# A change to a kernel

A Trainium2 kernel in raw Bass. Each change is traced through the code before it is run; then its result is given, and at the end why.

## The inputs

From the reference program:

~~~python
kernel_name = 'mk_xattn_ffn_d1_seqx_r2_f4ff48'
~~~

The reference program's inputs, by name, type and shape:

~~~text
x: float32 [2, 1024, 512]
ctx_768: float32 [2, 2048, 384]
L0_xattn_ln1_g: float32 [512]
L0_xattn_ln1_b: float32 [512]
L0_xattn_ln2_g: float32 [384]
L0_xattn_ln2_b: float32 [384]
L0_xattn_Wq: float32 [512, 512]
L0_xattn_bq: float32 [512]
L0_xattn_Wk: float32 [384, 512]
L0_xattn_bk: float32 [512]
L0_xattn_Wv: float32 [384, 512]
L0_xattn_bv: float32 [512]
L0_xattn_Wo: float32 [512, 512]
L0_xattn_bo: float32 [512]
L0_ffn_q_node_w: float32 [15, 512]
L0_ffn_q_node_b: float32 [15]
L0_ffn_q_w1: float32 [16, 512, 64]
L0_ffn_q_b1: float32 [16, 64]
L0_ffn_q_w2: float32 [16, 64, 512]
L0_ffn_q_b2: float32 [16, 512]
L0_ffn_k_node_w: float32 [15, 512]
L0_ffn_k_node_b: float32 [15]
L0_ffn_k_w1: float32 [16, 512, 64]
L0_ffn_k_b1: float32 [16, 64]
L0_ffn_k_w2: float32 [16, 64, 512]
L0_ffn_k_b2: float32 [16, 512]
L0_ffn_v_node_w: float32 [15, 512]
L0_ffn_v_node_b: float32 [15]
L0_ffn_v_w1: float32 [16, 512, 64]
L0_ffn_v_b1: float32 [16, 64]
L0_ffn_v_w2: float32 [16, 64, 512]
L0_ffn_v_b2: float32 [16, 512]
~~~

## The kernel

This version passes the check below. Parts that the changes do not touch are left out, as marked.

~~~python
from contextlib import ExitStack
import numpy as np
import concourse.bass as bass
from concourse import mybir
F32 = mybir.dt.float32
F32R = mybir.dt.float32r
F16 = mybir.dt.float16
I32 = mybir.dt.int32
ALU = mybir.AluOpType
ACT = mybir.ActivationFunctionType
AX = mybir.AxisListType
ds = bass.ds
P = 128
BANK = 512
EPS = 1e-5
def build(nc, x, ctx, ln1_g, ln1_b, ln2_g, ln2_b, Wq, bq, Wk, bk, Wv, bv, Wo, bo, trees, out):
    B, SQ, D = x.shape
    SC, DC = ctx.shape[1:]
    E = Wq.shape[1]
    KD, KC, KE = D // P, DC // P, E // P
    TQ, TC = SQ // P, SC // P
    NT = B * TQ
    NODES, _ = trees[0]["node_w"].shape
    LEAVES, _, HID = trees[0]["w1"].shape
    F = len(trees)
    SLOT_TILES = NT + LEAVES - 1
    HI_PAD = 32
# ... lines 28 to 31 left out
    SBANKS = SC // BANK
    KBANKS = SQ // BANK
    x_rows = x.rearrange("b s d -> (b s) d")
# ... lines 35 to 41 left out
    def sb(name, shape, dt=F32):
        return scope.enter_context(nc.sbuf_tensor(name, shape, dt))
    def sem(name):
        return top.enter_context(nc.semaphore(name))
    with top:
        pS = top.enter_context(nc.psum_tensor("pS", [P, 4 * BANK], F32))
        pT = [top.enter_context(nc.psum_tensor(f"pT{i}", [P, BANK], F32)) for i in range(2)]
        pZ = top.enter_context(nc.psum_tensor("pZ", [P, BANK], F32))
        pE = top.enter_context(nc.psum_tensor("pE", [P, BANK], F32))
        def bank(i):
            return pS[:, i * BANK:(i + 1) * BANK]
        ident = sb("ident", [P, P])
# ... lines 54 to 63 left out
        ctx_lo = sb("ctx_lo", [P, TC, DC], F32R)
        M_hi = sb("M_hi", [P, KD, DC], F32R)
        M_lo = sb("M_lo", [P, KD, DC], F32R)
        N_hi = sb("N_hi", [P, KC, D], F32R)
        N_lo = sb("N_lo", [P, KC, D], F32R)
        vectors = ((ln1_g, KD), (ln1_b, KD), (ln2_g, KC), (ln2_b, KC), (bq, KE), (bv, KE))
        NV = sum(k for _, k in vectors)
# ... lines 71 to 77 stand in the diff
        c_raw = [sb(f"c_raw{i}", [P, DC]) for i in range(4)]
        c_stats = [sb(f"c_stats{i}", [P, 6]) for i in range(2)]
        c_moments = [sb(f"c_moments{i}", [P, 2]) for i in range(2)]
        c_mean = sb("c_mean", [P, B * TC])
        c_var = sb("c_var", [P, B * TC])
        c_rstd = sb("c_rstd", [P, B * TC])
        x_raw = sb("x_raw", [P, D])
# ... lines 85 to 89 left out
        minus_half = sb("minus_half", [P, B * TC])
        scope = fold_scope = ExitStack()
        wq_raw = sb("wq_raw", [P, KD, E])
        wk_raw = sb("wk_raw", [P, KC, E])
        wv_raw = sb("wv_raw", [P, KC, E])
        wo_raw = sb("wo_raw", [P, KE, D])
        wqT = sb("wqT", [P, KE, D])
# ... lines 97 to 104 stand in the diff
        scope = cross_scope
# ... lines 106 to 112 stand in the diff
        PT_lo = sb("PT_lo", [P, TC * P], F32R)
        probs = sb("probs", [P, SC])
# ... lines 115 to 118 left out
        z_tile = sb("z_tile", [P, DC])
# ... lines 120 to 158 left out
        FT = F * NT
# ... lines 160 to 163 left out
        before = sb("before", [P, P], F16)
# ... lines 165 to 173 left out
        part = sb("part", [P, 2 * FT])
# ... lines 175 to 186 left out
        kT_hi, kT_lo, v_hi, v_lo = [None] * B, [None] * B, [None] * B, [None] * B
# ... lines 188 to 201 left out
        k_rows = sb("k_rows", [P, D])
# ... lines 203 to 218 left out
        cols_in = sem("cols_in")
# ... lines 220 to 229 left out
        M_full_ready = sem("M_full_ready")
        M_gained = sem("M_gained")
        M_hi_ready = sem("M_hi_ready")
        M_ready = sem("M_ready")
# ... lines 234 to 240 stand in the diff
        c_in1 = sem("c_in1")
        c_in2 = sem("c_in2")
# ... lines 243 to 246 left out
        c_var_step = sem("c_var_step")
        c_rooted = sem("c_rooted")
# ... lines 249 to 257 left out
        x_in = sem("x_in")
        x_norm_step = sem("x_norm_step")
        x_normed = sem("x_normed")
        x_turned = sem("x_turned")
# ... lines 262 to 268 stand in the diff
        raw_max_ready = sem("raw_max_ready")
        max_ready = sem("max_ready")
# ... lines 271 to 273 left out
        PT_ready = sem("PT_ready")
# ... lines 275 to 335 left out
        k_in = sem("k_in")
        v_in = sem("v_in")
        sk_turned = sem("sk_turned")
        kT_hi_ready = sem("kT_hi_ready")
        kT_ready = sem("kT_ready")
# ... lines 341 to 346 left out
        sq_ready = sem("sq_ready")
# ... lines 348 to 360 left out
        def split_product(pe, dst, left, right, first=True, last=True):
            pe.matmul(dst, left[0], right[0], start=first, stop=False)
            pe.matmul(dst, left[0], right[1], start=False, stop=False)
            return pe.matmul(dst, left[1], right[0], start=False, stop=last)
        def at_least(engine, semaphore, value):
            if not (isinstance(value, int) and value <= 0):
                engine.wait_ge(semaphore, value)
# ... lines 368 to 417 left out
        def _(sp):
            blocks = "(k p) n -> p k n"
            sp.dma_start(wq_raw[:, :, :], Wq.rearrange(blocks, p=P)).then_inc(wq_in, 16)
            sp.dma_start(wk_raw[:, :, :], Wk.rearrange(blocks, p=P)).then_inc(wk_in, 16)
            row = 0
            for src, k in vectors:
# ... lines 424 to 429 stand in the diff
                sp.dma_start(node_bias[:, own], tree["node_b"].rearrange("(a n) -> a n", a=1).broadcast_to([P, NODES])
                             ).then_inc(node_in, 16)
            sp.dma_start(wv_raw[:, :, :], Wv.rearrange(blocks, p=P)).then_inc(wv_in, 16)
            sp.dma_start(wo_raw[:, :, :], Wo.rearrange(blocks, p=P)).then_inc(wo_in, 16)
            c_in = [c_in0, c_in1, c_in2, c_in3]
            def context_load(t, slot):
                sp.dma_start(c_raw[slot][:, :], ctx_rows[ds(t * P, P), :]).then_inc(c_in[slot], 16)
            for slot in range(4):
                context_load(slot, slot)
            with sp.Fori(1, B * TC // 4) as i:
                for slot in range(4):
                    sp.wait_ge(c_stats_ready, i * 4 + (slot - 3))
                    context_load(i * 4 + slot, slot)
            def context_first(b):
                for slot in range(4):
                    if b:
                        sp.wait_ge(c_normed, b * TC + slot - 3)
                    else:
                        sp.wait_ge(c_stats_ready, B * TC + slot - 3)
                    context_load(b * TC + slot, slot)
            def context_rest(b):
                with sp.Fori(1, TC // 4) as i:
                    for slot in range(4):
                        sp.wait_ge(c_normed, i * 4 + (b * TC + slot - 3))
                        context_load(i * 4 + (b * TC + slot), slot)
            def query_load(n):
                at_least(sp, x_normed, n)
                sp.dma_start(x_raw[:, :], x_rows[ds(n * P, P), :]).then_inc(x_in, 16)
            def cross_rows(n, query_ahead, beside=None):
                if query_ahead:
                    query_load(n + 3)
                sp.dma_start(x_res[:, :], x_rows[ds(n * P, P), :]).then_inc(res_in, 16)
                if beside:
                    beside()
                sp.wait_ge(mid_ready, n + 1)
                sp.dma_start(mid_rows[ds(n * P, P), :], x_mid[:, :]).then_inc(mid_stored, 16)
                sp.wait_ge(mid_normed, n + 1)
                sp.dma_start(norm_rows[ds(n * P, P), :], x_norm[:, :]).then_inc(norm_stored, 16)
            query_load(0)
            context_first(0)
            context_rest(0)
            query_load(1)
            query_load(2)
            sp.wait_ge(M_ready, 1)
# ... lines 474 to 476 left out
            with sp.Fori(0, TQ - 1) as n:
# ... lines 478 to 502 left out
            def leaf_w2(f, l, n):
                src = trees[f]["w2"][ds(l, n), :, :].rearrange("l h n -> h l n")
                for dst in (w2_wide[f % 2][0:HID], w2_wide[f % 2][HID:P], w2_once[f % 2][0:HID]):
                    sp.dma_start(dst[:, ds(l, n), :], src).then_inc(w2_in, 16)
# ... lines 507 to 525 left out
            for f in range(F):
                n0 = SLOT_TILES * f
                def store(j, slot):
                    sp.wait_ge(y_ready, j + (n0 + 1))
                    sp.dma_start(slot_rows[f][ds(j * P, P), :], y_slot[slot][:, :]).then_inc(y_stored[slot], 16)
# ... lines 531 to 544 left out
            with sp.Fori(0, NT) as n:
                sp.dma_start(mid_tile[:, :], mid_rows[ds(n * P, P), :]).then_inc(mid_in, 16)
                sp.wait_ge(out_ready, n + 1)
                sp.dma_start(out_rows[ds(n * P, P), :], out_tile[:, :]).then_inc(out_stored, 16)
# ... lines 549 to 552 left out
        def _(pe):
            pe.wait_ge(ident_ready, 1)
            def turn_weights(raw, kin, dst_bank):
                for e in range(KE):
                    for k in range(kin):
                        last = pe.transpose(dst_bank(e)[:, k * P:(k + 1) * P], raw[:, k, e * P:(e + 1) * P], ident[:, :])
# ... lines 559 to 565 stand in the diff
            turn_weights(wk_raw, KC, lambda e: (pT[0], pT[1], pZ, pE)[e])
            pe.wait_ge(wv_in, 16)
            pe.wait_ge(wqT_ready, KE)
            turn_weights(wv_raw, KC, bank)
            pe.wait_ge(wkT_ready, KE)
# ... lines 571 to 576 left out
            for k in range(KD):
                if k == 3:
                    pe.wait_ge(M_full_ready, 1)
                for e in range(KE):
                    last = pe.matmul(m_bank[k][:, 0:DC], wqT[:, e, k * P:(k + 1) * P], wkT[:, e, :],
                                     start=e == 0, stop=e == KE - 1)
                last.then_inc(M_filled, 1)
            pe.wait_ge(wvT_ready, KE)
            pe.wait_ge(wo_in, 16)
            for c in range(KC):
# ... lines 587 to 605 stand in the diff
                    pe.wait_ge(N_ready, 1)
                    pe.wait_ge(bias_ready, 1)
                def turn(t, slot):
                    pe.wait_ge(c_normed, t + (TC * b + 1))
                    at_least(pe, cT_lo_ready, t + (TC * b - 3))
                    for k in range(KC):
                        last = pe.transpose(bank(slot)[:, k * P:(k + 1) * P], c_norm[slot][:, k * P:(k + 1) * P], ident[:, :])
# ... lines 613 to 618 stand in the diff
            def turn_x(n):
                pe.wait_ge(x_normed, n + 1)
                for k in range(KD):
                    last = pe.transpose(pT[0][:, k * P:(k + 1) * P], x_hat[:, k * P:(k + 1) * P], ident[:, :])
# ... lines 623 to 635 stand in the diff
                    pe.wait_ge(exp_ready, n + 1)
# ... lines 637 to 645 stand in the diff
                    last.then_inc(probs_turned, 1)
                def score(n, j):
                    if j == 0:
                        pe.wait_ge(q_ready, n + 1)
                    for c in range(KC):
                        last = split_product(pe, bank(j), (q_hi[:, c, :], q_lo[:, c, :]),
# ... lines 652 to 655 left out
                def weigh(n, part, parts=4):
                    if part == 0:
                        pe.wait_ge(PT_ready, n * SBANKS + SBANKS)
# ... lines 659 to 670 left out
                def project_out(e):
                    pe.wait_ge(zT_lo_ready, e + 1)
                    for c in range(KC):
                        cols = slice(c * P, (c + 1) * P)
# ... lines 675 to 688 left out
                def step(n, front, back, tail, ahead=True):
                    for j in range(SBANKS):
                        if back:
                            turn_probs(n - 1, j)
                        if tail and j == 3:
                            project_out(n - 2)
                        if front:
# ... lines 696 to 712 stand in the diff
                with pe.Fori(n0 + 1 if b else 2, n0 + TQ - 1) as n:
                    step(n, True, True, True)
                step(n0 + TQ - 1, True, True, True, ahead=n0 + TQ < NT)
                step(n0 + TQ, False, True, True, ahead=False)
                if n0 + TQ == NT:
                    step(NT + 1, False, False, True, ahead=False)
            turn_x(0)
# ... lines 720 to 726 stand in the diff
            def turn_b1(f):
                pe.wait_ge(b1_in, 32 * (f + 1))
                pe.transpose(pE[:, 0:LEAVES], b1_rows[:, :], ident[0:LEAVES, 0:LEAVES]).then_inc(b1_turned, 1)
# ... lines 730 to 744 left out
            for f in range(F):
                pe.wait_ge(split_ready, f + 1)
                for t in range(NT):
                    last = pe.matmul((pT[1], pZ, pT[0])[f][:, 0:HI_PAD], lo_hot[:, f * NT + t, :],
                                     hi_tok[:, f * NT + t, :], start=t == 0, stop=t == NT - 1)
# ... lines 750 to 755 stand in the diff
                if f:
                    turn_b1(f)
                def turn_rows(j, q):
                    pe.wait_ge(slot_in[q], (j + (n0 + 4 - q)) * 4)
                    at_least(pe, slotT_ready, j + (n0 - 1))
                    for k in range(KD):
                        last = pe.transpose(bank(q % 2)[:, k * P:(k + 1) * P], x_slot[q][:, k * P:(k + 1) * P], ident[:, :])
# ... lines 763 to 779 left out
                def step(m, q):
# ... lines 781 to 788 left out
                        pe.wait_ge(hT_ones, 2)
# ... lines 790 to 802 stand in the diff
                for k in range(KD):
                    last = pe.transpose(pE[:, k * P:(k + 1) * P], q_rows[:, k * P:(k + 1) * P], ident[:, :])
                last.then_inc(sq_turned, 1)
# ... lines 806 to 812 left out
            def sscore(n, j, b):
                if j == 0:
                    pe.wait_ge(sq_ready, n + 1)
                for k in range(KD):
                    cols = slice(k * P, (k + 1) * P)
# ... lines 818 to 831 left out
            def step(n, front, back, key):
                if isinstance(n, int) and n in (0, TQ):
                    pe.wait_ge(kT_ready, n + TQ)
                    pe.wait_ge(v_ready, n + TQ)
                for j in range(KBANKS):
                    if back is not None:
# ... lines 838 to 854 stand in the diff
            pe.wait_ge(sq_ready, 1)
            self_steps(pe, step)
        @block.scalar
        def _(act):
            for e in range(KE):
                act.wait_ge(wT_filled, e + 1)
                nc.scalar.copy(wqT[:, e, :], bank(e)).then_inc(wqT_ready, 1)
            for e in range(KE):
                act.wait_ge(wT_filled, 2 * KE + e + 1)
                nc.scalar.copy(wvT[:, e, :], bank(e)[:, 0:DC]).then_inc(wvT_ready, 1)
            m_bank = (pT[0], pT[1], pZ, pT[0])
            for k in range(KD):
                act.wait_ge(M_filled, k + 1)
                nc.scalar.copy(M_full[:, k, :], m_bank[k][:, 0:DC]).then_inc(M_full_ready, 1)
            for c in range(KC):
                act.wait_ge(N_filled, c + 1)
# ... lines 871 to 877 stand in the diff
                    act.wait_ge(c_normed, t + (TC * b + 1))
                    nc.scalar.copy(ctx_hi[:, ds(t, 1), :], c_norm[slot][:, :]).then_inc(c_hi_ready, 1)
                def turned_high(t, slot):
                    act.wait_ge(c_turned, t + (TC * b + 1))
                    nc.scalar.copy(ctxT_hi[:, :, ds(t * P, P)], bank(slot)[:, 0:DC].rearrange("p (k n) -> p k n", k=KC)
                                   ).then_inc(cT_hi_ready, 1)
                high(0, 0)
# ... lines 885 to 890 stand in the diff
                        turned_high(i * 4 + (slot - 1), (slot - 1) % 4)
                turned_high(TC - 1, 3)
            def x_high(n):
                act.wait_ge(x_turned, n + 1)
# ... lines 895 to 903 stand in the diff
                    act.wait_ge(probs_turned, n * SBANKS + (j + 1))
                    if j == 0:
                        at_least(act, z_filled, n)
                    nc.scalar.copy(PT_hi[:, j * BANK:(j + 1) * BANK], pT[j % 2][:, :]).then_inc(PT_hi_ready, 1)
                def exp(n):
                    act.wait_ge(max_ready, n + 1)
                    at_least(act, probs_turned, n * SBANKS)
                    nc.scalar.activation(probs[:, :], pS[:, 0:SC], ACT.Exp, bias=neg_max[:, 0:1], scale=CROSS_SCALE,
                                         accum_out=row_sum[:, ds(n, 1)]).then_inc(exp_ready, 1)
                def z_hi(e):
                    act.wait_ge(zT_ready, (e + 1) * KC)
                    nc.scalar.copy(zT_hi[:, :], zT[:, :]).then_inc(zT_hi_ready, 1)
                def norm_T(e):
                    act.wait_ge(n_turned, e + 1)
                    nc.scalar.copy(x_normT[:, :], pE[:, :]).then_inc(nT_ready, 1)
# ... lines 919 to 935 left out
                with act.Fori(n0 + 1 if b else 2, n0 + TQ - 1) as n:
                    step(n, True, True, True)
                step(n0 + TQ - 1, True, True, True, ahead=n0 + TQ < NT)
                step(n0 + TQ, False, True, True, ahead=False)
                if n0 + TQ == NT:
                    step(NT + 1, False, False, True, ahead=False)
# ... lines 942 to 950 stand in the diff
                nc.scalar.copy(b2_hi[:, :], b2_raw[:, :]).then_inc(b2_hi_ready, 1)
            def w2_high(f, l, i):
                landed = W2_IN if isinstance(i, int) and i == 0 else i * W2_IN
                act.wait_ge(w2_in, landed + w2_in_before(f))
                nc.scalar.copy(w2_hi[f % 2][:, ds(l, 1), :], w2_wide[f % 2][:, ds(l, 1), :]).then_inc(w2_hi_ready, 1)
# ... lines 956 to 962 stand in the diff
            b2_high(0)
            act.wait_ge(w2_wide_in, 32)
            for l in range(0, LEAVES, 4):
                nc.scalar.copy(w2_hi[0][:, l:l + 4, :], w2_wide[0][:, l:l + 4, :]).then_inc(w2_hi_ready, 4)
            for f in range(F):
                n0 = SLOT_TILES * f
                def take_w1(j, q):
# ... lines 970 to 972 left out
                    nc.scalar.copy(w1_leaf[q][:, :], w1[f % 2][:, ds(leaf, 1), :]).then_inc(w1_leaf_ready, 1)
                def rows_T(j, q):
                    act.wait_ge(slot_turned, j + (n0 + 1))
                    at_least(act, h_filled, j + (n0 - 1))
                    nc.scalar.copy(x_slotT[q][:, :], bank(q)).then_inc(slotT_ready, 1)
                def hidden_one(j, q):
# ... lines 979 to 982 left out
                    nc.scalar.copy(hT_one[q][0:HID, :], hidden_T[q][:, :]).then_inc(hT_one_ready, 1)
# ... lines 984 to 999 left out
            def query(n):
                act.wait_ge(sq_turned, n + 1)
                at_least(act, s_scored, n)
                nc.scalar.copy(sq_hi[:, :], pE[:, :]).then_inc(sq_hi_ready, 1)
            def sprobs_hi(n, j):
# ... lines 1005 to 1007 left out
                nc.scalar.copy(sPT_hi[:, j * BANK:(j + 1) * BANK], pT[j % 2][:, :]).then_inc(sPT_hi_ready, 1)
            def sexp(n):
                act.wait_ge(s_max_ready, n + 1)
                at_least(act, s_turned, n * KBANKS)
                nc.scalar.activation(sprobs[:, :], pS[:, 0:SQ], ACT.Exp, bias=sneg_max[:, 0:1], scale=SELF_SCALE,
                                     accum_out=srow_sum[:, ds(n, 1)]).then_inc(s_exp_ready, 1)
            def step(n, front, back, key):
# ... lines 1015 to 1021 left out
                if key:
# ... lines 1023 to 1025 left out
        @block.vector
        def _(dve):
# ... lines 1028 to 1036 stand in the diff
            dve.wait_ge(node_filled, 1)
            nc.vector.tensor_copy(nodeT[:, :, :].rearrange("p k n -> p (k n)"), pE[:, 0:KD * F * NODES]).then_inc(nodeT_ready, 1)
# ... lines 1039 to 1047 left out
            def context_keep(t, slot):
                dve.wait_ge(c_moments_ready, t + 1)
                nc.vector.tensor_copy(c_mean[:, ds(t, 1)], c_moments[slot % 2][:, 0:1]).then_inc(c_var_step, 1)
                nc.vector.tensor_scalar(c_var[:, ds(t, 1)], c_moments[slot % 2][:, 1:2], EPS, None, ALU.add).then_inc(c_var_step, 1)
            def context_measure(t, slot):
                edge = isinstance(t, int)
                if not edge or t < B * TC:
                    context_stats(t, slot)
                if not edge or 1 <= t <= B * TC:
                    context_moments(t - 1, (slot - 1) % 4)
                if not edge or t >= 2:
# ... lines 1059 to 1072 stand in the diff
            def x_apply(n):
                dve.wait_ge(x_rooted, n + 1)
                at_least(dve, x_turned, n)
                nc.vector.tensor_scalar(x_hat[:, :], x_raw[:, :], x_moments[:, 0:1], x_rstd[:, 0:1],
                                        ALU.subtract, ALU.mult).then_inc(x_normed, 1)
            def x_low(n):
                dve.wait_ge(xT_hi_ready, n + 1)
# ... lines 1080 to 1094 stand in the diff
            for c in range(KC):
                dve.wait_ge(N_hi_ready, c + 1)
# ... lines 1097 to 1109 stand in the diff
                    at_least(dve, c_hi_ready, t + (n0 - 3))
                    at_least(dve, c_lo_ready, t + (n0 - 3))
                    at_least(dve, c_turned, t + (n0 - 3))
                    nc.vector.tensor_scalar(c_norm[slot][:, :], c_raw[slot][:, :], c_mean[:, ds(t + n0, 1)],
                                            c_rstd[:, ds(t + n0, 1)], ALU.subtract, ALU.mult).then_inc(c_normed, 1)
                def low(t, slot):
# ... lines 1116 to 1127 stand in the diff
                        low(i * 4 + (slot - 2), (slot - 2) % 4)
                low(TC - 2, 2)
                low(TC - 1, 3)
            def cross(b):
                n0 = b * TQ
                def probs_lo(n, j):
                    dve.wait_ge(PT_hi_ready, n * SBANKS + (j + 1))
                    cols = slice(j * BANK, (j + 1) * BANK)
                    nc.vector.tensor_tensor(PT_lo[:, cols], pT[j % 2][:, :], PT_hi[:, cols].bitcast(F32), ALU.subtract
                                            ).then_inc(PT_ready, 1)
                def row_max(n):
# ... lines 1139 to 1141 left out
                    nc.vector.tensor_scalar(neg_max[:, :], raw_max[:, :], -CROSS_SCALE, None, ALU.mult).then_inc(max_ready, 1)
                def normalise(n):
                    dve.wait_ge(exp_ready, n + 1)
                    nc.vector.reciprocal(inv_sum[:, :], row_sum[:, ds(n, 1)]).then_inc(inv_ready, 1)
# ... lines 1146 to 1148 left out
                    nc.vector.tensor_scalar(z_tile[:, :], pZ[:, 0:DC], inv_sum[:, 0:1], None, ALU.mult).then_inc(z_ready, 1)
                def affine(e):
                    dve.wait_ge(z_turned, e + 1)
                    at_least(dve, zT_lo_ready, e)
                    for c in range(KC):
                        cols = slice(c * P, (c + 1) * P)
                        nc.vector.tensor_scalar(zT[:, cols], pE[:, cols], g2c[:, c:c + 1], b2c[:, c:c + 1],
                                                ALU.mult, ALU.add).then_inc(zT_ready, 1)
                def residual(e):
# ... lines 1158 to 1160 left out
                    nc.vector.tensor_tensor(x_mid[:, :], pE[:, :], x_resb[:, :], ALU.add).then_inc(mid_ready, 1)
# ... lines 1162 to 1164 left out
                def norm_mid(e):
# ... lines 1166 to 1168 left out
                    nc.vector.tensor_scalar(x_norm[:, :], x_mid[:, :], mid_moments[:, 0:1], mid_rstd[:, 0:1],
                                            ALU.subtract, ALU.mult).then_inc(mid_normed, 1)
# ... lines 1171 to 1202 left out
                with dve.Fori(n0 + 1 if b else 2, n0 + TQ - 1) as n:
                    step(n, True, True, True)
                step(n0 + TQ - 1, True, True, True, ahead=n0 + TQ < NT)
                step(n0 + TQ, False, True, True, ahead=False)
# ... lines 1207 to 1213 stand in the diff
                count[0] += 1
                instruction.then_inc(route_step, 1)
# ... lines 1216 to 1222 left out
            for k in range(len(reach)):
                wide = reach[k][:, :, :].rearrange("p t (n side) -> p t n side", side=2)
                own = right[:, :, 2 ** k - 1:2 ** (k + 1) - 1]
# ... lines 1226 to 1236 left out
            v.tensor_copy(w1[0][:, :, KD * HID], pE[:, 0:LEAVES]).then_inc(b1_placed, 1)
# ... lines 1238 to 1250 left out
            for f in range(F):
                own = place[:, f * NT:(f + 1) * NT, :]
                last = v.tensor_tensor(own, bank(f)[:, 0:NT * LEAVES].rearrange("p (t l) -> p t l", t=NT),
# ... lines 1254 to 1261 left out
            def one_hots(f):
                own = slice(f * NT, (f + 1) * NT)
                wide = [P, NT, HI_PAD]
# ... lines 1265 to 1268 left out
                wide = [P, NT, P]
# ... lines 1270 to 1278 left out
            for f in range(F):
                wide = [P, HI_PAD, LEAVES]
                last = v.tensor_tensor(leaf_cmp[:, f * HI_PAD:(f + 1) * HI_PAD, :],
# ... lines 1282 to 1290 left out
            table(2)
            y_stored = [y_stored0, y_stored1, y_stored2, y_stored3]
# ... lines 1293 to 1299 stand in the diff
                                ).then_inc(v_ready, 1)
            for f in range(F):
                n0 = SLOT_TILES * f
                if f:
                    dve.wait_ge(b1_turned, f + 1)
                    v.tensor_copy(w1[f % 2][:, :, KD * HID], pE[:, 0:LEAVES]).then_inc(b1_placed, 1)
                def hidden(j, q):
                    dve.wait_ge(h_filled, j + (n0 + 1))
                    at_least(dve, hT_one_ready, j + (n0 - 1))
                    v.tensor_scalar(hidden_T[q][:, :], pT[q][0:HID, 0:P], w1_leaf[q][0:HID, KD * HID:W1], 0.0,
                                    ALU.add, ALU.max).then_inc(hidden_ready, 1)
# ... lines 1311 to 1316 left out
                def result(j, q):
                    dve.wait_ge(y_filled, j + (n0 + 1))
                    at_least(dve, y_stored[q], (j + (n0 - q)) * 4)
                    v.tensor_copy(y_slot[q][:, :], bank(2 + q % 2)).then_inc(y_ready, 1)
# ... lines 1321 to 1326 left out
                def w2_low(l, i):
                    dve.wait_ge(w2_hi_ready, l + ((f + 1) * LEAVES + 1))
                    v.tensor_tensor(w2_lo[(f + 1) % 2][0:HID, ds(l, 1), :], w2_once[(f + 1) % 2][0:HID, ds(l, 1), :],
                                    w2_hi[(f + 1) % 2][0:HID, ds(l, 1), :].bitcast(F32),
                                    ALU.subtract).then_inc(w2_lo_ready, 1)
                if f + 1 < F:
                    dve.wait_ge(b2_hi_ready, f + 2)
                    v.tensor_tensor(b2_lo[:, :], b2_raw[:, :], b2_hi[:, :].bitcast(F32), ALU.subtract).then_inc(b2_ready, 1)
# ... lines 1335 to 1340 left out
            def sprobs_lo(n, j):
                dve.wait_ge(sPT_hi_ready, n * KBANKS + (j + 1))
                cols = slice(j * BANK, (j + 1) * BANK)
                v.tensor_tensor(sPT_lo[:, cols], pT[j % 2][:, :], sPT_hi[:, cols].bitcast(F32), ALU.subtract
                                ).then_inc(sPT_ready, 1)
            def srow_max(n):
# ... lines 1347 to 1349 left out
                v.tensor_scalar(sneg_max[:, :], sraw_max[:, :], -SELF_SCALE, None, ALU.mult).then_inc(s_max_ready, 1)
            def result(n):
                dve.wait_ge(s_exp_ready, n + 1)
                at_least(dve, out_ready, n)
                v.reciprocal(sinv_sum[:, :], srow_sum[:, ds(n, 1)]).then_inc(s_inv_ready, 1)
# ... lines 1355 to 1375 left out
        def _(pool):
            g = nc.gpsimd
            g.memset(ident[:, :], 0.0).then_inc(ident_zero, 1)
            pool.wait_ge(ident_zero, 1)
            g.affine_select(out=ident[:, :], in_=ident[:, :], compare_op=ALU.not_equal, fill=1.0, base=0,
# ... lines 1381 to 1388 stand in the diff
                pool.wait_ge(res_in, (e + 1) * 16)
                at_least(pool, mid_ready, e)
                g.tensor_tensor(x_resb[:, :], x_res[:, :], out_bias[:, :], ALU.add).then_inc(res_ready, 1)
                pool.wait_ge(zT_hi_ready, e + 1)
                g.tensor_tensor(zT_lo[:, :], zT[:, :], zT_hi[:, :].bitcast(F32), ALU.subtract).then_inc(zT_lo_ready, 1)
            def mid_root(e):
                root(pool, mid_rstd, mid_var, mid_norm_step, e * 3, mid_rooted)
            def context_low(b):
                def low(t, slot):
                    wait_apart(pool, c_hi_ready, t + (TC * b + 1))
                    g.tensor_tensor(ctx_lo[:, ds(t, 1), :], c_norm[slot][:, :], ctx_hi[:, ds(t, 1), :].bitcast(F32),
                                    ALU.subtract).then_inc(c_lo_ready, 1)
# ... lines 1401 to 1410 stand in the diff
                mid_root(e)
            tail(TQ - 2)
# ... lines 1413 to 1415 left out
            with pool.Fori(TQ - 1, NT - 3) as e:
# ... lines 1417 to 1434 left out
            g.tensor_tensor(b2_lo[:, :], b2_raw[:, :], b2_hi[:, :].bitcast(F32), ALU.subtract).then_inc(b2_ready, 1)
# ... lines 1436 to 1439 left out
            for l in range(0, LEAVES, 4):
                pool.wait_ge(w2_hi_ready, l + 4)
                g.tensor_tensor(w2_lo[0][0:HID, l:l + 4, :], w2_once[0][0:HID, l:l + 4, :],
                                w2_hi[0][0:HID, l:l + 4, :].bitcast(F32), ALU.subtract).then_inc(w2_lo_ready, 4)
# ... lines 1444 to 1504 left out
~~~

## The check

Each version is built for the chip and then run in the instruction-level simulator with its race detector on. The run must end, and the outputs must be finite and agree with the reference within bounds. A version can fail by a data race, a semaphore race, a deadlock, NaN or inf, wrong values, a read of memory that it has not written, or a refusal by the build. The simulator fills memory that was never written with NaN and refuses most reads of bytes that still belong to an earlier tile.

## Change 1, to the kernel above

~~~diff
--- before.py
+++ after.py
@@ -71,7 +71,7 @@
         columns = sb("columns", [P, NV])
         g1c, b1c, g2c, b2c, bqc, bvc = (
             columns[:, sum(k for _, k in vectors[:i]):sum(k for _, k in vectors[:i + 1])] for i in range(len(vectors)))
-        u_col = sb("u_col", [P, KC])
+        u_gain = sb("u_gain", [P, DC])
         out_bias = sb("out_bias", [P, D])
         nodeT = sb("nodeT", [P, KD, F * NODES])
         node_bias = sb("node_bias", [P, F * NODES])
@@ -97,8 +97,11 @@
         wkT = sb("wkT", [P, KE, DC])
         wvT = sb("wvT", [P, KE, DC])
         M_full = sb("M_full", [P, KD, DC])
-        M_gain = sb("M_gain", [P, KD, DC])
+        M_gain = wqT[:, 0:KD, 0:DC]
         bvB = sb("bvB", [P, KE, P])
+        bqB = sb("bqB", [P, KE, P])
+        b1B = sb("b1B", [P, KD, P])
+        g2B = sb("g2B", [P, DC])
         vector_rows = sb("vector_rows", [NV, P])
         node_raw = sb("node_raw", [F * NODES, D])
         fold_scope.close()
@@ -106,7 +109,7 @@
         c_norm = [sb(f"c_norm{i}", [P, DC]) for i in range(4)]
         xT_hi = sb("xT_hi", [P, D], F32R)
         xT_lo = sb("xT_lo", [P, D], F32R)
-        q_full = sb("q_full", [P, KC, P])
+        q_tile = sb("q_tile", [P, DC])
         q_hi = sb("q_hi", [P, KC, P], F32R)
         q_lo = sb("q_lo", [P, KC, P], F32R)
         PT_hi = sb("PT_hi", [P, TC * P], F32R)
@@ -234,7 +237,7 @@
         N_filled = sem("N_filled")
         N_hi_ready = sem("N_hi_ready")
         N_ready = sem("N_ready")
-        bvB_ready = sem("bvB_ready")
+        broadcast_ready = sem("broadcast_ready")
         bias_filled = sem("bias_filled")
         bias_ready = sem("bias_ready")
         c_in0 = sem("c_in0")
@@ -262,7 +265,8 @@
         xT_hi_ready = sem("xT_hi_ready")
         xT_lo_ready = sem("xT_lo_ready")
         q_filled = sem("q_filled")
-        q_full_ready = sem("q_full_ready")
+        q_tile_ready = sem("q_tile_ready")
+        q_turned = sem("q_turned")
         q_hi_ready = sem("q_hi_ready")
         q_ready = sem("q_ready")
         scored = sem("scored")
@@ -424,6 +428,7 @@
                 sp.dma_start(vector_rows[row:row + k, :], src.rearrange("(k p) -> k p", p=P)).then_inc(cols_in, 16)
                 row += k
             sp.dma_start(out_bias[:, :], bo.rearrange("(a n) -> a n", a=1).broadcast_to([P, D])).then_inc(cols_in, 16)
+            sp.dma_start(g2B[:, :], ln2_g.rearrange("(a n) -> a n", a=1).broadcast_to([P, DC])).then_inc(cols_in, 16)
             for f, tree in enumerate(trees):
                 own = slice(f * NODES, (f + 1) * NODES)
                 sp.dma_start(node_raw[own, :], tree["node_w"]).then_inc(node_in, 16)
@@ -559,7 +564,7 @@
                     last.then_inc(wT_filled, 1)
             pe.wait_ge(wq_in, 16)
             turn_weights(wq_raw, KD, bank)
-            pe.wait_ge(cols_in, 16 * (len(vectors) + 1))
+            pe.wait_ge(cols_in, 16 * (len(vectors) + 2))
             pe.transpose(pE[:, 0:NV], vector_rows[:, :], ident[0:NV, 0:NV]).then_inc(cols_filled, 1)
             pe.wait_ge(wk_in, 16)
             pe.wait_ge(columns_ready, 1)
@@ -587,19 +592,17 @@
                 for e in range(KE):
                     last = pe.matmul(bank(c), wvT[:, e, c * P:(c + 1) * P], wo_raw[:, e, :], start=e == 0, stop=e == KE - 1)
                 last.then_inc(N_filled, 1)
-            pe.wait_ge(bvB_ready, 1)
+            pe.wait_ge(broadcast_ready, 1)
             for e in range(KE):
                 pe.matmul(bank(3), bvB[:, e, :], wo_raw[:, e, :], start=e == 0, stop=e == KE - 1)
             pe.wait_ge(nodeT_ready, 1)
             pe.wait_ge(M_full_ready, KD)
-            for c in range(KC):
-                for e in range(KE):
-                    pe.matmul(pE[:, c:c + 1], wkT[:, e, c * P:(c + 1) * P], bqc[:, e:e + 1], start=e == 0, stop=False)
-                for k in range(KD):
-                    last = pe.matmul(pE[:, c:c + 1], M_full[:, k, c * P:(c + 1) * P], b1c[:, k:k + 1],
-                                     start=False, stop=k == KD - 1)
+            for e in range(KE):
+                pe.matmul(pE[:, 0:DC], bqB[:, e, :], wkT[:, e, :], start=e == 0, stop=False)
+            for k in range(KD):
+                last = pe.matmul(pE[:, 0:DC], b1B[:, k, :], M_full[:, k, :], start=False, stop=k == KD - 1)
             last.then_inc(bias_filled, 1)
-            def turn_context(b):
+            def turn_context(b, beside=None):
                 if b:
                     pe.wait_ge(exp_ready, TQ * b)
                 else:
@@ -613,6 +616,8 @@
                     last.then_inc(c_turned, 1)
                 for t in range(4):
                     turn(t, t)
+                if beside:
+                    beside()
                 with pe.Fori(1, TC // 4) as i:
                     for slot in range(4):
                         turn(i * 4 + slot, slot)
@@ -623,13 +628,16 @@
                 last.then_inc(x_turned, 1)
             def project_query(n):
                 pe.wait_ge(xT_lo_ready, n + 1)
+                for k in range(KD):
+                    own = slice(k * P, (k + 1) * P)
+                    last = split_product(pe, pT[1][:, 0:DC], (xT_hi[:, own], xT_lo[:, own]),
+                                         (M_hi[:, k, :], M_lo[:, k, :]), k == 0, k == KD - 1)
+                last.then_inc(q_filled, 1)
+            def turn_query(n):
+                pe.wait_ge(q_tile_ready, n + 1)
                 for c in range(KC):
-                    cols = slice(c * P, (c + 1) * P)
-                    for k in range(KD):
-                        own = slice(k * P, (k + 1) * P)
-                        last = split_product(pe, pT[1][:, cols], (M_hi[:, k, cols], M_lo[:, k, cols]),
-                                             (xT_hi[:, own], xT_lo[:, own]), k == 0, k == KD - 1)
-                last.then_inc(q_filled, 1)
+                    last = pe.transpose(pT[0][:, c * P:(c + 1) * P], q_tile[:, c * P:(c + 1) * P], ident[:, :])
+                last.then_inc(q_turned, 1)
             def cross(b):
                 n0 = b * TQ
                 def turn_probs(n, j):
@@ -637,9 +645,9 @@
                     at_least(pe, PT_ready, n * SBANKS + (j - 1))
                     queries = min(n + 2, NT) if isinstance(n, int) else n + 2
                     if j == 0:
-                        pe.wait_ge(xT_lo_ready, queries)
+                        pe.wait_ge(q_ready, queries)
                     if j == 1:
-                        pe.wait_ge(q_full_ready, queries)
+                        pe.wait_ge(q_tile_ready, queries)
                     for k in range(4):
                         blk = (4 * j + k) * P
                         last = pe.transpose(pT[j % 2][:, k * P:(k + 1) * P], probs[:, blk:blk + P], ident[:, :])
@@ -696,17 +704,21 @@
                             score(n, j)
                         if tail and j == 0:
                             turn_z(n - 2)
+                    if ahead:
+                        if back:
+                            pe.wait_ge(PT_ready, n * SBANKS - 1)
+                        turn_x(n + 1)
                     for part in range(4):
                         if back:
                             weigh(n - 1, part)
-                        if ahead and part == 0:
-                            turn_x(n + 1)
                         if tail and part == 1:
                             turn_norm(n - 2)
-                        if ahead and part == 2:
+                        if ahead and part == 1:
                             project_query(n + 1)
                         if tail and part == 2:
                             score_nodes(n - 2)
+                        if ahead and part == 2:
+                            turn_query(n + 1)
                 step(n0, True, False, False)
                 if b == 0:
                     step(1, True, True, False)
@@ -720,7 +732,7 @@
             pe.wait_ge(M_ready, 1)
             project_query(0)
             for b in range(B):
-                turn_context(b)
+                turn_context(b, None if b else lambda: turn_query(0))
                 pe.wait_ge(cT_lo_ready, TC * (b + 1))
                 pe.wait_ge(c_lo_ready, TC * (b + 1))
                 cross(b)
@@ -750,6 +762,12 @@
                 last.then_inc(slots_filled, 1)
             pe.wait_ge(tile_leaf_ready, 1)
             pe.wait_ge(tables_ready, F)
+            def keys_turned(t, psum):
+                pe.wait_ge(k_in, (t + 1) * 16)
+                at_least(pe, kT_ready, t)
+                for k in range(KD):
+                    last = pe.transpose(psum[:, k * P:(k + 1) * P], k_rows[:, k * P:(k + 1) * P], ident[:, :])
+                last.then_inc(sk_turned, 1)
             for f in range(F):
                 n0 = SLOT_TILES * f
                 slot_in = [slot_in0, slot_in1, slot_in2, slot_in3]
@@ -790,13 +808,9 @@
                     if not edge or 2 <= m:
                         second_layer(m - 2, q % 2)
                 def turn_keys(t):
-                    pe.wait_ge(k_in, (t + 1) * 16)
                     if isinstance(t, int) and t == 0:
                         pe.wait_ge(b1_placed, F)
-                    at_least(pe, kT_ready, t)
-                    for k in range(KD):
-                        last = pe.transpose(pE[:, k * P:(k + 1) * P], k_rows[:, k * P:(k + 1) * P], ident[:, :])
-                    last.then_inc(sk_turned, 1)
+                    keys_turned(t, pE)
                 walk(pe, step, n0, key_tile=turn_keys if f == F - 1 else None)
             def turn_query(n):
                 pe.wait_ge(sq_in, (n + 1) * 16)
@@ -838,17 +852,13 @@
                         sturn(n - 1, j)
                     if front is not None:
                         sscore(n, j, front)
+                if key:
+                    keys_turned(n + TQ, bank(2))
                 if not isinstance(n, int) or n + 1 < NT:
-                    if key:
-                        pe.wait_ge(kT_ready, n + TQ)
                     pe.wait_ge(sq_ready, n + 1)
                     turn_query(n + 1)
                 if back is not None:
                     sweigh(n - 1, 0, back)
-                if key:
-                    pe.wait_ge(sq_ready, n + 2)
-                    turn_keys(n + TQ)
-                if back is not None:
                     sweigh(n - 1, 1, back)
             pe.wait_ge(kT_ready, TQ)
             turn_query(0)
@@ -871,7 +881,7 @@
                 nc.scalar.copy(N_hi[:, c, :], bank(c)).then_inc(N_hi_ready, 1)
             act.wait_ge(M_gained, KD)
             nc.scalar.copy(M_hi[:, :, :], M_gain[:, :, :]).then_inc(M_hi_ready, 1)
-            def context(b):
+            def context(b, beside=None):
                 if b:
                     act.wait_ge(z_filled, TQ * b)
                 def high(t, slot):
@@ -885,6 +895,8 @@
                 for t in range(1, 4):
                     high(t, t)
                     turned_high(t - 1, t - 1)
+                if beside:
+                    beside()
                 with act.Fori(1, TC // 4) as i:
                     for slot in range(4):
                         high(i * 4 + slot, slot)
@@ -895,9 +907,9 @@
                 at_least(act, q_filled, n)
                 nc.scalar.copy(xT_hi[:, :], pT[0][:, :]).then_inc(xT_hi_ready, 1)
             def query_high(n):
-                act.wait_ge(q_full_ready, n + 1)
+                act.wait_ge(q_turned, n + 1)
                 at_least(act, scored, n)
-                nc.scalar.copy(q_hi[:, :, :], q_full[:, :, :]).then_inc(q_hi_ready, 1)
+                nc.scalar.copy(q_hi[:, :, :], pT[0][:, 0:DC].rearrange("p (c n) -> p c n", c=KC)).then_inc(q_hi_ready, 1)
             def cross(b):
                 n0 = b * TQ
                 def probs_hi(n, j):
@@ -942,9 +954,8 @@
             act.wait_ge(M_ready, 1)
             act.wait_ge(bias_ready, 1)
             x_high(0)
-            query_high(0)
             for b in range(B):
-                context(b)
+                context(b, None if b else lambda: query_high(0))
                 cross(b)
             def b2_high(f):
                 act.wait_ge(b2_in, 16 * (f + 1))
@@ -956,7 +967,7 @@
             def key_high(t, t0=0):
                 b = t0 // TQ
                 act.wait_ge(sk_turned, t + (t0 + 1))
-                nc.scalar.copy(kT_hi[b][:, :, ds(t * P, P)], pE[:, :].rearrange("p (k n) -> p k n", k=KD)
+                nc.scalar.copy(kT_hi[b][:, :, ds(t * P, P)], (bank(2) if b else pE[:, :]).rearrange("p (k n) -> p k n", k=KD)
                                ).then_inc(kT_hi_ready, 1)
                 act.wait_ge(v_in, (t + (t0 + 1)) * 16)
                 nc.scalar.copy(v_hi[b][:, ds(t, 1), :], v_rows[:, :]).then_inc(v_hi_ready, 1)
@@ -1028,9 +1039,10 @@
             dve.wait_ge(cols_filled, 1)
             nc.vector.tensor_copy(columns[:, :], pE[:, 0:NV]).then_inc(columns_ready, 1)
             dve.wait_ge(columns_ready, 1)
-            for e in range(KE):
-                last = nc.vector.tensor_copy(bvB[:, e, :], bvc[:, e:e + 1].broadcast_to([P, P]))
-            last.then_inc(bvB_ready, 1)
+            for wide, column, blocks in ((bvB, bvc, KE), (bqB, bqc, KE), (b1B, b1c, KD)):
+                for k in range(blocks):
+                    last = nc.vector.tensor_copy(wide[:, k, :], column[:, k:k + 1].broadcast_to([P, P]))
+            last.then_inc(broadcast_ready, 1)
             for e in range(KE):
                 dve.wait_ge(wT_filled, KE + e + 1)
                 nc.vector.tensor_copy(wkT[:, e, :], (pT[0], pT[1], pZ, pE)[e][:, 0:DC]).then_inc(wkT_ready, 1)
@@ -1059,14 +1071,13 @@
                     context_keep(t - 2, (slot - 2) % 4)
             for t in range(4):
                 context_measure(t, t)
-            with dve.Fori(1, B * TC // 4) as i:
+            with dve.Fori(1, TC // 4) as i:
                 for slot in range(4):
                     context_measure(i * 4 + slot, slot)
-            for t in range(B * TC, B * TC + 2):
-                context_measure(t, t % 4)
+            dve.wait_ge(M_full_ready, KD)
             for k in range(KD):
-                dve.wait_ge(M_full_ready, k + 1)
-                nc.vector.tensor_scalar(M_gain[:, k, :], M_full[:, k, :], g1c[:, k:k + 1], None, ALU.mult).then_inc(M_gained, 1)
+                nc.vector.scalar_tensor_tensor(M_gain[:, k, :], M_full[:, k, :], g1c[:, k:k + 1], g2B[:, :],
+                                               ALU.mult, ALU.mult).then_inc(M_gained, 1)
             def x_norm_tile(n):
                 dve.wait_ge(x_in, (n + 1) * 16)
                 measure(dve, x_raw[:, :], x_stats, x_moments, x_var, x_norm_step, n * 3, 1.0 + EPS, EPS * EPS)
@@ -1080,15 +1091,18 @@
                 nc.vector.tensor_tensor(xT_lo[:, :], pT[0][:, :], xT_hi[:, :].bitcast(F32), ALU.subtract).then_inc(xT_lo_ready, 1)
             def query(n):
                 dve.wait_ge(q_filled, n + 1)
-                at_least(dve, q_ready, n)
-                for c in range(KC):
-                    last = nc.vector.tensor_scalar(q_full[:, c, :], pT[1][:, c * P:(c + 1) * P], u_col[:, c:c + 1],
-                                                   g2c[:, c:c + 1], ALU.add, ALU.mult)
-                last.then_inc(q_full_ready, 1)
+                at_least(dve, q_turned, n)
+                nc.vector.tensor_tensor(q_tile[:, :], pT[1][:, 0:DC], u_gain[:, :], ALU.add).then_inc(q_tile_ready, 1)
             def query_low(n):
                 dve.wait_ge(q_hi_ready, n + 1)
-                nc.vector.tensor_tensor(q_lo[:, :, :], q_full[:, :, :], q_hi[:, :, :].bitcast(F32), ALU.subtract).then_inc(q_ready, 1)
+                nc.vector.tensor_tensor(q_lo[:, :, :], pT[0][:, 0:DC].rearrange("p (c n) -> p c n", c=KC),
+                                        q_hi[:, :, :].bitcast(F32), ALU.subtract).then_inc(q_ready, 1)
             x_norm_tile(0)
+            with dve.Fori(TC // 4, B * TC // 4) as i:
+                for slot in range(4):
+                    context_measure(i * 4 + slot, slot)
+            for t in range(B * TC, B * TC + 2):
+                context_measure(t, t % 4)
             dve.wait_ge(M_hi_ready, 1)
             nc.vector.tensor_tensor(M_lo[:, :, :], M_gain[:, :, :], M_hi[:, :, :].bitcast(F32), ALU.subtract).then_inc(M_ready, 1)
             x_apply(0)
@@ -1097,13 +1111,12 @@
                 last = nc.vector.tensor_tensor(N_lo[:, c, :], bank(c), N_hi[:, c, :].bitcast(F32), ALU.subtract)
             last.then_inc(N_ready, 1)
             dve.wait_ge(bias_filled, 1)
-            nc.vector.tensor_copy(u_col[:, :], pE[:, 0:KC])
+            nc.vector.tensor_tensor(u_gain[:, :], pE[:, 0:DC], g2B[:, :], ALU.mult)
             nc.vector.tensor_tensor(out_bias[:, :], bank(3), out_bias[:, :], ALU.add).then_inc(bias_ready, 1)
             dve.wait_ge(bias_ready, 1)
             x_low(0)
             query(0)
-            query_low(0)
-            def context(b):
+            def context(b, beside=None):
                 n0 = TC * b
                 def norm(t, slot):
                     dve.wait_ge(c_in[slot], (t + (n0 + B * TC + 4 - slot)) * 4)
@@ -1116,12 +1129,13 @@
                     dve.wait_ge(cT_hi_ready, t + (n0 + 1))
                     nc.vector.tensor_tensor(ctxT_lo[:, :, ds(t * P, P)], bank(slot)[:, 0:DC].rearrange("p (k n) -> p k n", k=KC),
                                             ctxT_hi[:, :, ds(t * P, P)].bitcast(F32), ALU.subtract).then_inc(cT_lo_ready, 1)
-                if b == 0:
-                    dve.wait_ge(c_rooted, 1)
+                dve.wait_ge(c_rooted, b + 1)
                 for t in range(4):
                     norm(t, t)
                     if t >= 2:
                         low(t - 2, t - 2)
+                if beside:
+                    beside()
                 with dve.Fori(1, TC // 4) as i:
                     for slot in range(4):
                         norm(i * 4 + slot, slot)
@@ -1207,7 +1221,7 @@
                 if n0 + TQ == NT:
                     step(NT + 1, False, False, True, ahead=False)
             for b in range(B):
-                context(b)
+                context(b, None if b else lambda: query_low(0))
                 cross(b)
             count = [0]
             def then(instruction):
@@ -1293,7 +1307,7 @@
             def key_low(t, t0=0):
                 b = t0 // TQ
                 dve.wait_ge(kT_hi_ready, t + (t0 + 1))
-                v.tensor_tensor(kT_lo[b][:, :, ds(t * P, P)], pE[:, :].rearrange("p (k n) -> p k n", k=KD),
+                v.tensor_tensor(kT_lo[b][:, :, ds(t * P, P)], (bank(2) if b else pE[:, :]).rearrange("p (k n) -> p k n", k=KD),
                                 kT_hi[b][:, :, ds(t * P, P)].bitcast(F32), ALU.subtract).then_inc(kT_ready, 1)
                 dve.wait_ge(v_hi_ready, t + (t0 + 1))
                 v.tensor_tensor(v_lo[b][:, ds(t, 1), :], v_rows[:, :], v_hi[b][:, ds(t, 1), :].bitcast(F32), ALU.subtract
@@ -1381,8 +1395,6 @@
                             pattern=[[-1, P]], channel_multiplier=1).then_inc(ident_ready, 1)
             g.memset(minus_half[:, :], -0.5).then_inc(half_ready, 1)
             pool.wait_ge(half_ready, 1)
-            pool.wait_ge(c_var_step, 2 * B * TC)
-            g.tensor_tensor(c_rstd[:, :], c_var[:, :], minus_half[:, :], ALU.pow).then_inc(c_rooted, 1)
             def x_root(n):
                 root(pool, x_rstd, x_var, x_norm_step, n * 3, x_rooted)
             def tail(e):
@@ -1401,10 +1413,16 @@
                 with pool.Fori(0, TC // 4) as i:
                     for slot in range(4):
                         low(i * 4 + slot, slot)
+            def context_roots(b):
+                pool.wait_ge(c_var_step, 2 * (b + 1) * TC)
+                own = slice(b * TC, (b + 1) * TC)
+                g.tensor_tensor(c_rstd[:, own], c_var[:, own], minus_half[:, 0:TC], ALU.pow).then_inc(c_rooted, 1)
             x_root(0)
+            context_roots(0)
             context_low(0)
             x_root(1)
             x_root(2)
+            context_roots(1)
             with pool.Fori(0, TQ - 2) as e:
                 tail(e)
                 x_root(e + 3)
~~~

### Trace

1. Hunks in order.
- SBUF: `u_col` becomes `u_gain` [P, DC]; `M_gain` becomes a view of `wqT`; `bqB`, `b1B`, `g2B` are new in the fold scope; `q_full` becomes `q_tile` [P, DC].
- Semaphores: `broadcast_ready`, `q_tile_ready`, `q_turned`.
- SP: one more DMA (`g2B`) on `cols_in`; the PE wait goes from 112 to 128.
- PE: bias row into `pE[:, 0:DC]`; a `beside` hook in `turn_context`; `project_query` into `pT[1][:, 0:DC]`; new `turn_query` into `pT[0]`; new waits in `turn_probs`; `step` reordered.
- PE self phase: `keys_turned` into `bank(2)`, two waits removed.
- ACT: `query_high` reads `pT[0]` and moves into `context(0)`; `key_high` reads `bank(2)` for b = 1.
- DVE: three broadcasts; the measure loop is split; `M_gain` by `scalar_tensor_tensor`; `query`, `query_low`, `u_gain`; `c_rooted` at b + 1; `key_low`.
- Pool: `context_roots(b)` per batch.

2. Sizes. `turn_x` fills `pT[0]` with KD blocks, `m_bank` has four entries and wkT uses four banks, so KD = KE = 4 and D = 512. `kT_ready, n + TQ` and the two `context_roots` calls point to B = 2. `pS[:, 0:SC]` with `range(SBANKS)` and `j == 3` gives SBANKS = 4, TC = 16. DC is at most 512.

3. `cols_in`: 6 vectors + `out_bias` + `g2B` = 8 DMAs, 128 in all, and PE waits for `16 * (6 + 2)` = 128. DVE reads `g2B` after `cols_filled`, which follows that wait. Closed.

4. Does `M_gain` overwrite `wqT` while PE reads it? DVE waits `M_full_ready, KD`; the fourth ACT copy follows `M_filled` = 4, which the last `wqT` matmul posts. The alias is closed by that wait. The view is [P, 4, DC] inside [P, 4, 512]. ACT reads it after `M_gained, KD`.

5. The new bias. `bqB[p, e, j]` = bq[e·128 + p], so `bqB.T @ wkT` puts the row bq·Wkᵀ on every partition, and `b1B.T @ M_full` adds b1·M. One group, `start` on the first matmul only, width DC within one bank. `broadcast_ready` sits on the last DVE copy. `u_gain` = u·g2 and `M_gain` = g1·M·g2, so xM_gain + u_gain equals (xM·g1 + u)·g2, the old q. All SBUF inputs start at partition 0 and each DVE op has at most one PSUM input. `query(0)` reads `u_gain` after `dve.wait_ge(bias_ready, 1)`, with another DVE op in between.

6. Fold-scope lifetime: `g2B`, `bqB`, `b1B` and `wqT` are in the fold scope, from whose start `c_norm`, `xT_hi`, `q_tile` and the other tensors of the cross scope are laid out after `fold_scope.close()`. ACT's `x_high(0)` follows `M_ready` and `bias_ready`; DVE's writes come after its own `bias_ready` wait. The last reads of those tensors are the `M_lo` subtract, the bias matmuls and the `u_gain` multiply, all before those two counts. Space: `M_gain` (up to 8 KiB) leaves the fold scope; 2 + 2 + at most 2 KiB arrive, and `u_gain` adds at most 2 KiB. The total cannot be formed from the printed lines.

7. Start-up, for a cycle. DVE measures tiles 0..15, which needs only loads gated by its own `c_stats_ready`, then `M_gain`, then `x_norm_tile(0)`. That needs `x_in` = 16. SP issues `query_load(0)` only after its loop `sp.Fori(1, B * TC // 4)`, and with B·TC = 32 that loop runs i = 1..7. At i = 7, slot 3, it waits `c_stats_ready >= 7*4 + 0` = 28.

8. How far has `c_stats_ready` got when DVE reaches `x_norm_tile(0)`? `context_stats` was run for t = 0..3 and, in `dve.Fori(1, TC // 4)` (i = 1..3), for t = 4..15: 16 tiles. Its body is left out. The count per tile follows from SP's printed waits: the load of tile 4 into slot 0 waits for 1, tile 5 for 2, and `context_first(0)` waits `B * TC + slot - 3`, up to 32 at slot 3. So one increment per tile, 32 in all, and the value stands at 16.

9. SP by hand. i = 1: waits 1, 2, 3, 4, loads tiles 4..7. i = 3: waits 9..12, loads 12..15. i = 4: waits 13, 14, 15, 16, loads 16..19; all met. i = 5, slot 0: `sp.wait_ge(c_stats_ready, 5*4 - 3)` = 17. The seventeenth increment comes from the stats of tile 16, which now sit in `with dve.Fori(TC // 4, B * TC // 4) as i`, placed after `x_norm_tile(0)`. That function opens with `dve.wait_ge(x_in, (n + 1) * 16)`. Between the loop and `query_load(0)` SP prints only definitions, and `query_load` is the only printed increment of `x_in`. No hunk moves `query_load(0)` ahead of the loop.

10. The cycle: SP waits for `c_stats_ready` = 17 before it can reach the `x_raw` load; DVE waits for `x_in` = 16 before it can post increment 17. In the passing version the full measure loop stood before `x_norm_tile(0)`, so all 32 increments came first. For any TC with B = 2, DVE stops at TC, while SP's last wait is 2·TC − 4, larger whenever TC > 4; even TC = 8 blocks (12 against 8). Pool stops in `x_root(0)` on `x_norm_step`, PE in `turn_x(0)` or `M_ready`, ACT after the `M_hi` copy. This holds on every schedule.

11. Does anything fail before that point? The accesses that run first are those of steps 3 and 4, the broadcasts and bias matmuls of step 5 and ACT's `M_hi` copy, each closed by a printed wait. PE's bias matmul into `pE` follows `nodeT_ready`; lines 571 to 576 are left out. `scalar_tensor_tensor` has three SBUF operands from partition 0, which meets the start-partition comparison in the Trainium skill, "VectorE: DVE Perf Modes".

12. The remaining places, never reached. `turn_query(0)` writes `pT[0]` after `q_tile_ready`, which follows `x_low(0)` on DVE. In `step`, `turn_x(n + 1)` waits `PT_ready, n * SBANKS - 1`, the j = 2 read of `pT[0]`; `turn_probs` j = 0 waits `q_ready`, posted by the last reader of `pT[0]`. In the self phase `keys_turned(n + TQ, bank(2))` is safe only if scores use banks 0 and 1 and `sexp` reads `pS[:, 0:SQ]` below column 1024. The next keys wait `kT_ready, t`. `context_roots(1)` waits for `c_var_step` = 64, reachable once the second measure loop runs.

13. Weighing. The SP–DVE cycle of steps 7 to 10 is certain and comes in the set-up phase, before any cross-attention step. A space refusal cannot be shown and the growth is small; possible races in step 12 lie later. The forecast is a deadlock: SP stuck at `c_stats_ready >= 17`, DVE stuck at `x_in >= 16`.

Verdict before the run: it deadlocks (chance of passing: 4 in 100).

### Result

The version deadlocked.

~~~text
DeadlockException: Deadlock detected!
simulate(): machine quiescent with 18 timeline(s) still parked — deadlock:
  Core 0: DVE waits for SP, SP waits for DVE.
  The program has branches, so an instruction said to be still to come may never run.
  Core 0: DVE is stuck at I-5795 (BNStats, kernel.py:377): x_in (Sem145) is 0 and must be >= 16. SP I-127 (DMACopy, kernel.py:462) would add 16, but comes 12 instructions after I
~~~

## Trying a fix

Steps 7 to 10 found this fault: DVE stands at `x_in` 0 of 16, and SP's `x_raw` load, which would add 16, lies beyond its context loop. The message is cut after "12 instructions after I". The repair issues that load before the loop and keeps the split measurement.

~~~diff
--- before.py
+++ after.py
@@ -442,4 +442,5 @@
             for slot in range(4):
                 context_load(slot, slot)
+            sp.dma_start(x_raw[:, :], x_rows[ds(0, P), :]).then_inc(x_in, 16)
             with sp.Fori(1, B * TC // 4) as i:
                 for slot in range(4):
@@ -471,5 +472,4 @@
                 sp.wait_ge(mid_normed, n + 1)
                 sp.dma_start(norm_rows[ds(n * P, P), :], x_norm[:, :]).then_inc(norm_stored, 16)
-            query_load(0)
             context_first(0)
             context_rest(0)
~~~

The first load of `x_raw` needs no earlier count, so `x_in` reaches 16 and DVE can go on to the statistics of tile 16. The total on `x_in` and all later query loads stay the same, and no space is added. The main risk is a second fault that the deadlock hid: the left-out step orders on ACT and DVE must fit the new `turn_query`, and `bank(2)` must be free of self-attention scores. A pass is more likely than not. Chance of passing: 77 in 100.

The patched version passed the check.

The run confirms that the hoisted load breaks the cycle and that the left-out step orders and `bank(2)` raised no second fault in the simulator; the patched version was not run on a chip. The patch cures the fault: it adds no wait and gives up no part of the change, and the split measurement stays. The other hunks passed together, so none is proven alone. Moving `x_norm_tile(0)` back behind the second measure loop on DVE would also remove this cycle, but it would take back the early `x_norm_tile(0)`.

## Why change 1 failed

Each engine runs its own stream in order, so a wait holds back everything written behind it, a DMA that another engine needs included. The order on each stream comes from the kernel's code. Before the change all the tile statistics came before `x_norm_tile(0)` on DVE, so SP could always finish its loop and reach `query_load(0)`. A chip would hang too: the Trainium skill, "Debugging Trainium Hangs", gives an unsatisfiable set of semaphore waits as a cause.

The trace in hindsight. Steps 7 to 10 decided it, and the message names the pair of engines that they name. Step 2 inferred B = 2 and TC = 16 rather than reading them. Step 8 inferred one `c_stats_ready` increment per tile, because the body of `context_stats` is left out. Steps 6, 11 and 12 rested partly on left-out lines. The first run settles the space doubt of step 6, since the build went through. The patched version leaves `keys_turned(n + TQ, bank(2))` untouched and passes, so the doubt in step 12 is closed for the simulator only.

To carry over. When a consumer's loop is split or a wait is moved earlier on one engine, find the DMA or instruction that meets the moved wait. Then check that every wait ahead of it on its own queue can be met by increments that do not themselves need the moved wait to pass, directly or through another engine.
